# A change to a kernel

A Trainium2 kernel in raw Bass. Each change is traced through the code before it is run; then its result is given, and at the end why.

## The inputs

From the reference program:

~~~python
kernel_name = 'mk_seq_preln_d2_jaxref_r8_31c526'
~~~

The reference program's inputs, by name, type and shape:

~~~text
L0_attn_x: float32 [2, 1024, 128]
L0_attn_Wq: float32 [128, 128]
L0_attn_bq: float32 [128]
L0_attn_Wk: float32 [128, 128]
L0_attn_bk: float32 [128]
L0_attn_Wv: float32 [128, 128]
L0_attn_bv: float32 [128]
L0_attn_Wo: float32 [128, 128]
L0_attn_bo: float32 [128]
L0_ffn_w_gate: float32 [352, 128]
L0_ffn_w_up: float32 [352, 128]
L0_ffn_w_down: float32 [128, 352]
L1_attn_log_A: float32 [128, 32]
L1_attn_B_w: float32 [32, 128]
L1_attn_B_b: float32 [32]
L1_attn_C_w: float32 [32, 128]
L1_attn_C_b: float32 [32]
L1_attn_D_skip: float32 [128]
L1_attn_dt_w: float32 [128, 128]
L1_attn_dt_b: float32 [128]
L1_ffn_gate_w: float32 [128, 8]
L1_ffn_w1: float32 [8, 128, 512]
L1_ffn_b1: float32 [8, 512]
L1_ffn_w2: float32 [8, 512, 128]
L1_ffn_b2: float32 [8, 128]
~~~

## The kernel

This version passes the check below. Parts that the changes do not touch are left out, as marked.

~~~python
from contextlib import ExitStack
import numpy as np
import concourse.bass as bass
from concourse import mybir
F32 = mybir.dt.float32
BF16 = mybir.dt.bfloat16
F32R = mybir.dt.float32r
I32 = mybir.dt.int32
ALU = mybir.AluOpType
ACT = mybir.ActivationFunctionType
AX = mybir.AxisListType
P = 128
BATCH = 2
SEQ = 1024
TOKENS = BATCH * SEQ
D = 128
TILES = TOKENS // P
BANK = 512
CHUNKS = TOKENS // BANK
EPS = 1e-5
HEADS = 16
HD = D // HEADS
QUAD = 4
PASSES = BATCH * HEADS // QUAD
QC = QUAD * HD
KT = SEQ // P
PARTS = 3
PROD = PARTS * PARTS * HD
ROWS = 96
ATT_SCALE = 1.0 / float(np.sqrt(np.float32(HD)))
VW = 16
STEPS = 2 * KT
MAX_TILES = 2
SETS = 3
# ... lines 35 to 38 left out
FFN = 352
# ... lines 40 to 42 left out
NSTATE = 32
EXPERTS = 8
# ... lines 45 to 49 left out
def build_kernel(nc, i, out):
    ctx = ExitStack()
    def sb(name, shape, dt=F32):
        return ctx.enter_context(nc.sbuf_tensor(name, shape, dt))
    def sem(name):
        return ctx.enter_context(nc.semaphore(name))
    with ctx:
        ps = ctx.enter_context(nc.psum_tensor("ps", [P, 8, BANK], F32))
        x = sb("x", [P, TILES, D])
        xc = sb("xc", [P, TILES, D])
        sq = sb("sq", [P, TILES, D])
# ... lines 61 to 74 left out
        sel_b = sb("sel_b", [P, NSTATE], BF16)
        wgate = sb("wgate", [P, EXPERTS])
        b1r = sb("b1r", [EXPERTS * HT, P])
        b2 = sb("b2", [EXPERTS, D])
        tri = sb("tri", [P, EXPERTS, EXPERTS])
        ssm_t = sb("ssm_t", [P, 3, D])
        b1t = sb("b1t", [P, (EXPERTS + 2) * HT])
        b1_now = sb("b1_now", [P, 2, HT])
        phase = ExitStack()
        def sb(name, shape, dt=F32):
            return phase.enter_context(nc.sbuf_tensor(name, shape, dt))
        w4 = sb("w4", [P, 4, D])
        perm = sb("perm", [P, 2, P])
        cos = sb("cos", [P, SEQ])
        sin = sb("sin", [P, SEQ])
        rot = sb("rot", [P, 2, 3, BANK])
        rest = sb("rest", [P, 2, BANK])
        parts = sb("parts", [P, CHUNKS, PARTS, BANK], BF16)
# ... lines 93 to 98 stand in the diff
        wt = sb("wt", [P, 6, D])
        bqk = sb("bqk", [P, 2])
        bperm = sb("bperm", [P, 2, 2])
# ... lines 102 to 112 stand in the diff
        fe = sb("fe", [P, 2, QMAX])
        fblk = sb("fblk", [P, 2, 3, QMAX // QB])
        hid = sb("hid", [P, 2, QMAX])
        hid_q = sb("hid_q", [P, 2, QMAX])
        hid_t = sb("hid_t", [P, 3, BANK])
        gu = sb("gu", [P, 2, 2, QMAX])
        phase.close()
        dbx = sb("dbx", [P, RING, SEQ])
        hst = sb("hst", [P, RING, SEQ])
        cbr = sb("cbr", [P, RING, SEQ])
        hc = sb("hc", [P, RING, SEQ])
        ln_u = sb("ln_u", [P, SEQ])
        a_neg = sb("a_neg", [P, NSTATE])
        dt = sb("dt", [P, TOKENS])
        dtx = sb("dtx", [P, TOKENS])
        zt = sb("zt", [P, TOKENS])
        bc32 = sb("bc32", [P, 2, TOKENS])
        bcp = sb("bcp", [P, TOKENS], BF16)
# ... lines 131 to 136 left out
        act_t = sb("act_t", [P, 2, HT, BANK])
        act_h = sb("act_h", [P, 2, HT, BANK], F32R)
        act_l = sb("act_l", [P, 2, HT, BANK], F32R)
        gate = sb("gate", [P, 2, TOKENS])
        term = sb("term", [P, BANK])
# ... lines 142 to 151 left out
        q_dram = nc.dram_tensor("q_dram", (PASSES, 2, PARTS, QC, BANK), BF16, kind="Internal").ap()
        k_dram = nc.dram_tensor("k_dram", (PASSES, 2, PARTS, QC, BANK), BF16, kind="Internal").ap()
        o_dram = nc.dram_tensor("o_dram", (PASSES, P, SEQ), F32, kind="Internal").ap()
        c_dram = nc.dram_tensor("c_dram", (EXPERTS, TOKENS), F32, kind="Internal").ap()
        s_dram = nc.dram_tensor("s_dram", (BATCH, NSTATE, SEQ), F32, kind="Internal").ap()
        r_dram = nc.dram_tensor("r_dram", (BATCH, HEADS, SEQ), F32, kind="Internal").ap()
# ... lines 158 to 162 left out
        s_rstd = sem("s_rstd")
        s_normed = sem("s_normed")
        s_turned = sem("s_turned")
        s_xt = sem("s_xt")
        s_v1 = sem("s_v1")
        s_p1 = sem("s_p1")
        s_wt_ps = sem("s_wt_ps")
        s_wt = sem("s_wt")
        s_proj = sem("s_proj")
        s_rope_read = sem("s_rope_read")
        s_rope = sem("s_rope")
        s_part1 = sem("s_part1")
        s_rest = sem("s_rest")
        s_part2 = sem("s_part2")
        s_part3 = sem("s_part3")
        s_parts_out = [sem(f"s_parts_out{n}") for n in range(CHUNKS)]
        s_v_ps = sem("s_v_ps")
        s_v = sem("s_v")
# ... lines 181 to 186 stand in the diff
        s_nrow = [sem(f"s_nrow{n}") for n in range(2)]
        s_st = sem("s_st")
        s_exp = sem("s_exp")
        s_pv = sem("s_pv")
        s_o = sem("s_o")
        s_o_out = [sem(f"s_o_out{n}") for n in range(2)]
        s_vq = sem("s_vq")
        s_od = [sem(f"s_od{n}") for n in range(2)]
        s_num = sem("s_num")
        s_rden = sem("s_rden")
        s_ready = sem("s_ready")
        s_att = sem("s_att")
        s_y = sem("s_y")
        s_res = sem("s_res")
        s_out = sem("s_out")
        s_wf = sem("s_wf")
        s_wfz = sem("s_wfz")
        s_quant = sem("s_quant")
# ... lines 205 to 232 left out
        s_c_out = [sem(f"s_c_out{n}") for n in range(BATCH)]
# ... lines 234 to 252 left out
        s_mstep = sem("s_mstep")
# ... lines 254 to 274 left out
        def bc(ap2, n):
            return ap2.unsqueeze(2).to_broadcast([ap2.shape[0], ap2.shape[1], n])
        def abar(slot):
            return ps[:, 2 + 2 * (slot % 2):4 + 2 * (slot % 2), :].rearrange("p k t -> p (k t)")
        def norm_dve_a(k, h):
            a, b = h * TILES // 2, (h + 1) * TILES // 2
            dve_step(nc.vector.tensor_reduce(stat[:, 0, a:b], x[:, a:b, :], AX.X, ALU.add))
# ... lines 282 to 286 left out
        def norm_dve_var(k, h):
            a, b = h * TILES // 2, (h + 1) * TILES // 2
            nc.vector.wait_ge(s_squared, 2 * k + h + 1)
            nc.vector.tensor_reduce(stat[:, 2, a:b], sq[:, a:b, :], AX.X, ALU.add).then_inc(s_var, 1)
# ... lines 291 to 300 left out
        def norm_act(k, h):
# ... lines 302 to 308 left out
            nc.scalar.activation(sq[:, a:b, :], xc[:, a:b, :], ACT.Square).then_inc(s_squared, 1)
# ... lines 310 to 317 left out
        def turn_pe(k, g, bank=None):
# ... lines 319 to 322 left out
            for j in range(4):
                mm = nc.tensor.transpose(ps[:, bank, j * P:(j + 1) * P], xc[:, 4 * g + j, :], ident[:])
            mm.then_inc(s_turned, 1)
        def turn_act(k, g, bank=None):
# ... lines 327 to 330 left out
            if k == 3:
                nc.scalar.wait_ge(s_skip, BATCH)
            nc.scalar.activation(xt[:, g * BANK:(g + 1) * BANK], ps[:, bank, :], ACT.Copy).then_inc(s_xt, 1)
# ... lines 334 to 339 left out
        def quant(n, src, dst, ready, free=None, scaled=None, before_last=None):
# ... lines 341 to 344 left out
            if n >= 2:
                nc.vector.wait_ge(s_quant, n - 1)
            dve_step(nc.vector.tensor_reduce(blk[:, 0], blocks(src), AX.X, ALU.max, apply_absolute_value=True))
            dve_step(nc.vector.tensor_scalar(blk[:, 1], blk[:, 0], 1.0 / 6.0, 1e-12, ALU.mult, ALU.max))
            dve_step(nc.vector.reciprocal(blk[:, 2], blk[:, 1]))
            dve_step(nc.vector.scalar_tensor_tensor(blocks(q), blocks(src), BELOW, bc(blk[:, 2], QB), ALU.mult, ALU.mult))
            if scaled:
                scaled()
            dve_step(nc.vector.tensor_scalar(e.bitcast(I32), q.bitcast(I32), EXP_BITS, HALF_BIT,
                                             ALU.bitwise_and, ALU.bitwise_or))
            dve_step(nc.vector.tensor_scalar(e, e, 1.5, 2.0 ** 22, ALU.max, ALU.mult))
            dve_step(nc.vector.tensor_tensor(q, q, e, ALU.add))
            dve_step(nc.vector.tensor_tensor(q, q, e, ALU.subtract))
            if before_last:
                before_last()
            if free:
                nc.vector.wait_ge(*free)
            nc.vector.tensor_tensor(blocks(dst), blocks(q), bc(blk[:, 1], QB), ALU.mult).then_inc(s_quant, 1)
# ... lines 363 to 368 stand in the diff
            for h in range(2):
                sp.dma_start(x[:, 8 * h:8 * h + 8, :], xv[:, 8 * h:8 * h + 8, :]).then_inc(s_x[h], 16)
            sp.dma_start(ident[:], i["ident"]).then_inc(s_const, 16)
            for n, w in enumerate(("Wq", "Wk", "Wv", "Wo")):
                sp.dma_start(w4[:, n, :], i["L0_attn_" + w]).then_inc(s_const, 16)
            sp.dma_start(perm[:], i["perm"].rearrange("n p c -> p n c")).then_inc(s_const, 16)
            for n, b in enumerate(("bq", "bk")):
                sp.dma_start(bqk[:, n:n + 1], i["L0_attn_" + b].rearrange("(p o) -> p o", o=1)).then_inc(s_const, 16)
            sp.dma_start(cos[:], i["cos"]).then_inc(s_const, 16)
            sp.dma_start(sin[:], i["sin"]).then_inc(s_const, 16)
            for b, t in (("bv", bv_all), ("bo", bo_all)):
                sp.dma_start(t[:], i["L0_attn_" + b].rearrange("(o c) -> o c", o=1).to_broadcast([P, D])).then_inc(s_const, 16)
            sp.wait_ge(s_fill, 1)
            for n in range(SETS):
                for k, t in enumerate((qs[n], ks[n])):
                    sp.dma_start(t[PROD:ROWS].rearrange("n f (a h) t -> n (f a) (h t)", h=2), fill[:, k]).then_inc(s_set, 16)
            sp.wait_ge(s_wfz, 1)
            for n, w in enumerate(("gate", "up")):
# ... lines 387 to 392 left out
            sp.dma_start(wdt[:], i["L1_attn_dt_w"]).then_inc(s_w34, 16)
            sp.dma_start(cols[:, 0:1], col("dt_b")).then_inc(s_w34, 16)
            sp.dma_start(cols[:, 3:4], col("D_skip")).then_inc(s_w34, 16)
            for n in range(4):
                rows = slice(NSTATE * n, NSTATE * (n + 1))
                for m, w in enumerate("BC"):
                    sp.dma_start(wbc[rows, m], i[f"L1_attn_{w}_w"]).then_inc(s_w34, 16)
                    sp.dma_start(cols[rows, 1 + m:2 + m], col(w + "_b")).then_inc(s_w34, 16)
            sp.dma_start(log_a[:], i["L1_attn_log_A"]).then_inc(s_w34, 16)
            sp.dma_start(sel[:], i["sel"]).then_inc(s_w34, 16)
            sp.dma_start(wgate[:], i["L1_ffn_gate_w"]).then_inc(s_w34, 16)
            sp.dma_start(b1r[:], i["L1_ffn_b1"].rearrange("e (h p) -> (e h) p", p=P)).then_inc(s_w34, 16)
            sp.dma_start(b2[:], i["L1_ffn_b2"]).then_inc(s_w34, 16)
            sp.dma_start(tri[:], i["tri"]).then_inc(s_w34, 16)
            def store_parts(u):
                c, kind = divmod(u, 2)
                sp.wait_ge(s_part3, u + 1)
                dst = (q_dram, k_dram)[kind]
# ... lines 411 to 416 stand in the diff
                        "o n (d h) t -> (o n d) (h t)", h=QUAD).unsqueeze(1).to_broadcast([PARTS * HD, PARTS, QUAD * BANK])).then_inc(s_qk[p], 16)
                    for a in range(PARTS):
                        sp.dma_start(ks[p][HD * PARTS * a:HD * PARTS * (a + 1), f], k_dram[bass.ds(it, 1), f].rearrange(
                            "o n (d h) t -> d (o n) (h t)", h=QUAD)).then_inc(s_qk[p], 16)
                sp.dma_start(qs[p][PROD:PROD + 2], fill[0:16, 0, 0:BANK]).then_inc(s_qk[p], 16)
            def store_maxima(it, p, half):
                sp.wait_ge(s_nmax, 2 * it + half + 1)
                for z in range(4):
                    sp.dma_start(
                        qs[p][PROD:PROD + 2, half].rearrange("n h (q t) -> n (h q) t", t=P)[:, :, 32 * z:32 * z + 32],
                        nmax_t[32 * z:32 * z + 32, half, :]).then_inc(s_nrow[half], 16)
            def store_out(it, half):
                sp.wait_ge(s_o, 2 * it + half + 2)
                sp.dma_start(o_dram[bass.ds(it, 1), :, half * BANK:(half + 1) * BANK].rearrange("o r t -> (o r) t"),
                             o_sb[:, half, :]).then_inc(s_o_out[half], 16)
            for u in range(CHUNKS):
                store_parts(u)
            for n in range(CHUNKS):
# ... lines 435 to 440 stand in the diff
            for n in range(CHUNKS):
                sp.wait_ge(s_parts_out[n], 16 * QUAD * 2)
            store_maxima(0, 0, 0)
            store_maxima(0, 0, 1)
            def one_pass(it, p, more, again=None):
                if more:
                    store_maxima(it + 1, (p + 1) % SETS, 0)
# ... lines 448 to 453 stand in the diff
                    store_maxima(it + 1, (p + 1) % SETS, 1)
            def load_out(b):
                sp.wait_ge(s_o_out[0], 16 * (4 * b + 4 + 1))
                sp.wait_ge(s_o_out[1], 16 * (4 * b + 4 + 1))
                rows = o_dram[4 * b:4 * b + 4].rearrange("q (h r) t -> (q h) r t", r=32)
                sp.dma_start(den[:, b], rows[:, HD]).then_inc(s_od[b], 16)
                sp.dma_start(num[:, b * SEQ:(b + 1) * SEQ], rows[:, 0:HD]).then_inc(s_num, 16)
                sp.wait_ge(s_rden, b + 1)
                sp.dma_start(r_dram[b].rearrange("h (c t) -> (h c) t", c=P // HEADS), den[:, b]).then_inc(s_od[b], 16)
                sp.wait_ge(s_od[b], 32)
                sp.dma_start(rden[:, b], r_dram[b].unsqueeze(1).to_broadcast([HEADS, HD, SEQ])).then_inc(s_num, 16)
                sp.wait_ge(s_num, 32 * (b + 1))
                sp.sem_inc(s_ready, 1)
            with sp.Fori(0, PASSES // SETS) as r:
                for p in range(SETS):
                    one_pass(SETS * r + p, p, True, (SETS * r + p + SETS) % PASSES)
            load_out(0)
            one_pass(PASSES - 2, 0, True)
            one_pass(PASSES - 1, 1, False)
            load_out(1)
            def load_expert(e, p):
                sp.dma_start(w12[p][:, 0], i["L1_ffn_w1"][bass.ds(e, 1)].rearrange("o c h -> c (o h)")).then_inc(s_w12[p], 16)
                sp.dma_start(w12[p][:, 1].rearrange("p (t c) -> p t c", c=D),
                             i["L1_ffn_w2"][bass.ds(e, 1)].rearrange("o (t p) c -> p (o t) c", p=P)).then_inc(s_w12[p], 16)
            def load_gate(e, p):
                sp.dma_start(gate[:, p], c_dram[bass.ds(e, 1)].to_broadcast([P, TOKENS])).then_inc(s_gate[p], 16)
# ... lines 480 to 482 left out
            def load_c(b, n, slot):
                m = NSTATE * b + n
                if not (isinstance(m, int) and m < RING):
                    sp.wait_ge(s_hc, m - RING + 1)
                sp.dma_start(cbr[:, slot], s_dram[b, bass.ds(n, 1)].to_broadcast([P, SEQ])).then_inc(s_c[slot], 16)
            for b in range(BATCH):
                sp.wait_ge(s_bc, 4 * (b + 1))
                sp.dma_start(s_dram[b], bc32[0:NSTATE, 1, b * SEQ:(b + 1) * SEQ]).then_inc(s_c_out[b], 16)
# ... lines 491 to 495 left out
            for b in range(BATCH):
# ... lines 497 to 515 left out
        def _(pool):
# ... lines 517 to 523 left out
            for n in range(SETS):
# ... lines 525 to 540 left out
            def values(it, p):
                nc.gpsimd.tensor_copy(vq[p][:, :, :, 0:HD], v[:, bass.ds(it, 1)].rearrange(
                    "p o k (h d) -> p (o k) h d", d=HD)).then_inc(s_vq, 1)
            pool.wait_ge(s_v, 4)
            for p in range(SETS):
                values(p, p)
            with pool.Fori(1, PASSES // SETS) as r:
                for p in range(SETS):
                    pool.wait_ge(s_pv, STEPS * (SETS * (r - 1) + p + 1))
                    values(SETS * r + p, p)
            for p in range(PASSES % SETS):
                pool.wait_ge(s_pv, STEPS * (SETS * (PASSES // SETS - 1) + p + 1))
                values(PASSES - PASSES % SETS + p, p)
# ... lines 554 to 557 left out
            def outflow(b, n, slot, turn):
# ... lines 559 to 561 left out
                if not (isinstance(m, int) and m < RING):
                    pool.wait_ge(s_y3, m - RING + 1)
                nc.gpsimd.tensor_tensor(hc[:, slot], hst[:, slot], cbr[:, slot], ALU.mult).then_inc(s_hc, 1)
            for b in range(BATCH):
# ... lines 566 to 571 left out
            def split_weights(e, p):
                pool.wait_ge(s_w12[p], 16 * (e + 2 - p))
                nc.gpsimd.tensor_tensor(w12_h[:, p], w12[p], zero[:].unsqueeze(2).to_broadcast([P, 2, HIDDEN]),
# ... lines 575 to 577 left out
            pool.wait_ge(s_hc, BATCH * NSTATE)
            pool.wait_ge(s_skip, BATCH)
# ... lines 580 to 589 left out
        def _(act):
# ... lines 591 to 601 left out
            for u in range(2 * CHUNKS):
                b = u % 2
                act.wait_ge(s_rope, u + 1)
                if u >= CHUNKS:
                    act.wait_ge(s_parts_out[u % CHUNKS], 16 * QUAD)
# ... lines 607 to 613 left out
            def one_pass(it, first, between={}):
                for s in range(STEPS):
                    if s in between:
                        between[s]()
                    for j in range(4):
                        n = 4 * s + j
                        if j == 0 and s >= 2:
                            act.wait_ge(s_pv, STEPS * it + s - 1)
                        act.wait_ge(s_st, 4 * STEPS * it + n + 1)
                        nc.scalar.activation(prob[:, n % 8], ps[:, 4 + (first + n) % 3], ACT.Exp,
                                             scale=ATT_SCALE).then_inc(s_exp, 1)
                    if s == KT:
                        evacuate(it, 0)
                evacuate(it, 1)
            def evacuate(it, half):
                act.wait_ge(s_pv, STEPS * it + KT * (half + 1))
                act.wait_ge(s_o_out[half], 16 * (it + 1))
                nc.scalar.activation(o_sb[:, half], ps[:, 7], ACT.Copy).then_inc(s_o, 1)
            for half in range(2):
                act.sem_inc(s_o_out[half], 16)
            with act.Fori(0, PASSES // SETS) as r:
                for p in range(SETS):
                    one_pass(SETS * r + p, 4 * STEPS * p)
            one_pass(PASSES - 2, 0)
# ... lines 638 to 642 left out
            def turned_x(g, bank):
                act.wait_ge(s_turned, 4 + g + 1)
                act.wait_ge(s_v_ps, 4)
                nc.scalar.activation(xt[:, g * BANK:(g + 1) * BANK], ps[:, bank, :], ACT.Copy).then_inc(s_xt, 1)
            def turned_hidden(g):
                for j in range(3):
                    rows = min(P, FFN - j * P)
# ... lines 650 to 652 left out
                    nc.scalar.activation(hid_t[0:rows, j], ps[0:rows, 4 + j], ACT.Copy).then_inc(s_ht, 1)
            def evacuated(p):
                g, m = divmod(p, 2)
                w = slice(m * 2 * FFN, (m + 1) * 2 * FFN)
# ... lines 657 to 664 left out
            one_pass(PASSES - 1, 4 * STEPS, {
# ... lines 666 to 687 left out
            def z_projected(c):
                w = slice(c * BANK, (c + 1) * BANK)
                act.wait_ge(s_zps, 3 * c + 1)
                nc.scalar.activation(zt[:, w], ps[:, 3], ACT.Identity, bias=cols[:, 0:1]).then_inc(s_z, 1)
            def softplus_exp(b):
                w = slice(b * SEQ, (b + 1) * SEQ)
# ... lines 694 to 697 left out
            def first_parts(b):
                w = slice(b * SEQ, (b + 1) * SEQ)
                act.wait_ge(s_bc, 4 * (b + 1))
                nc.scalar.activation(bcp[:, w], bc32[:, 0, w], ACT.Copy).then_inc(s_bp, 1)
            def softplus_ln(b):
                w = slice(b * SEQ, (b + 1) * SEQ)
# ... lines 704 to 707 left out
            def second_parts(b):
                w = slice(b * SEQ, (b + 1) * SEQ)
# ... lines 710 to 723 left out
            def factors(b, n, slot):
                m = NSTATE * b + n
                if not (isinstance(m, int) and m < 2):
                    act.wait_ge(s_scan, m - 1)
                nc.scalar.activation(abar(slot), dt[:, b * SEQ:(b + 1) * SEQ], ACT.Exp,
                                     scale=a_neg[:, bass.ds(n, 1)]).then_inc(s_abar, 1)
# ... lines 730 to 732 left out
            for b in range(BATCH):
# ... lines 734 to 742 left out
            def turn_and_round(g):
                turn_act(3, g)
                nc.scalar.activation(xh[:, g * BANK:(g + 1) * BANK], ps[:, g], ACT.Copy).then_inc(s_xh, 1)
# ... lines 746 to 769 left out
            for n in range(2):
                act.wait_ge(s_combt_ps, n + 1)
                nc.scalar.activation(comb_t[:, n * SEQ:(n + 1) * SEQ].rearrange("e (g t) -> e g t", t=BANK), ps[0:EXPERTS, 4:6],
                                     ACT.Copy).then_inc(s_combt, 1)
            for c in range(CHUNKS):
                act.wait_ge(s_b2, c + 1)
                nc.scalar.activation(acc[:, c * BANK:(c + 1) * BANK], ps[:, 4 + c % 2], ACT.Copy).then_inc(s_acc, 1)
# ... lines 777 to 786 left out
        def _(dve):
# ... lines 788 to 797 left out
            for u in range(2 * CHUNKS):
                c, kind = divmod(u, 2)
                b = u % 2
                t0 = (c % 2) * BANK
                dve.wait_ge(s_proj, u + 1)
                if u >= 2:
                    dve.wait_ge(s_rest, u - 1)
                nc.vector.scalar_tensor_tensor(rot[:, b, 0], ps[:, 4 + 2 * b], bperm[:, 0, kind:kind + 1],
                                               cos[:, t0:t0 + BANK], ALU.add, ALU.mult)
                ins = nc.vector.scalar_tensor_tensor(rot[:, b, 1], ps[:, 5 + 2 * b], bperm[:, 1, kind:kind + 1],
                                                     sin[:, t0:t0 + BANK], ALU.add, ALU.mult)
                ins.then_inc(s_rope_read, 1)
                dve.wait_ge(s_rope_read, u + 1)
                nc.vector.tensor_tensor(rot[:, b, 2], rot[:, b, 0], rot[:, b, 1], ALU.add).then_inc(s_rope, 1)
            for g in range(4):
                b, k0 = divmod(4 * g, KT)
                dve.wait_ge(s_v_ps, g + 1)
                for j in range(4):
                    ins = nc.vector.tensor_tensor(v[:, 4 * b:4 * b + 4, k0 + j, :],
                                                  ps[:, g, j * P:(j + 1) * P].rearrange("p (q c) -> p q c", c=QC),
                                                  bv_all[:].rearrange("p (q c) -> p q c", c=QC), ALU.add)
                ins.then_inc(s_v, 1)
# ... lines 820 to 835 stand in the diff
            with dve.Fori(1, PASSES - 1) as it:
                maxima(it)
            def inverse_denominators(b):
                dve.wait_ge(s_od[b], 16)
                nc.vector.reciprocal(den[:, b], den[:, b]).then_inc(s_rden, 1)
            def attention_out(b):
                w = slice(b * SEQ, (b + 1) * SEQ)
                dve.wait_ge(s_ready, b + 1)
                nc.vector.tensor_tensor(num[:, w], num[:, w], rden[:, b], ALU.mult).then_inc(s_att, 1)
                for g in (2 * b, 2 * b + 1):
                    dve_step(nc.vector.tensor_tensor(x[:, 4 * g:4 * g + 4, :], x[:, 4 * g:4 * g + 4, :],
                                                     bo_all[:].unsqueeze(1).to_broadcast([P, 4, D]), ALU.add))
                    dve.wait_ge(s_y, g + 1)
                    nc.vector.tensor_tensor(x[:, 4 * g:4 * g + 4, :], x[:, 4 * g:4 * g + 4, :],
                                            ps[:, 4 * b + g % 2, :].rearrange("p (t c) -> p t c", c=D), ALU.add).then_inc(s_res, 1)
            inverse_denominators(0)
            maxima(PASSES - 1)
            attention_out(0)
            dve.wait_ge(s_res, 2)
            norm_dve_a(1, 0)
            dve.wait_ge(s_qk[SETS - 1], LOADS * (PASSES // SETS + 1))
            quant(0, wf[:], wfq[:], (s_wf, 16 * 5), scaled=lambda: norm_dve_var(1, 0), before_last=lambda: norm_dve_scale(1, 0))
            quant(1, x_half(xc, 0), x_half(sq, 0), (s_normed, 3))
            def hidden(g, **order):
                for m in range(2):
                    p = 2 * g + m
                    w = slice(m * 2 * FFN, (m + 1) * 2 * FFN)
                    dve.wait_ge(s_silu, 2 * p + 2)
                    nc.vector.tensor_tensor(hid[:, g % 2, w], gu[:, g % 2, 0, w], gu[:, g % 2, 1, w],
                                            ALU.mult).then_inc(s_hid, 1)
                quant(HID_PIECE[g], hid[:, g % 2], hid_q[:, g % 2], (s_hid, 2 * g + 2), **order)
            def down(g):
                dve.wait_ge(s_down, g + 1)
                nc.vector.tensor_tensor(x[:, 4 * g:4 * g + 4, :], x[:, 4 * g:4 * g + 4, :],
                                        ps[:, 7].rearrange("p (t c) -> p t c", c=D), ALU.add).then_inc(s_res, 1)
            hidden(0, scaled=lambda: inverse_denominators(1))
            attention_out(1)
            dve.wait_ge(s_res, 4)
            norm_dve_a(1, 1)
            hidden(1, scaled=lambda: norm_dve_var(1, 1), before_last=lambda: norm_dve_scale(1, 1))
            down(0)
            quant(4, x_half(xc, 1), x_half(sq, 1), (s_normed, 4))
# ... lines 878 to 883 left out
            def bc_projected(c):
                w = slice(c * BANK, (c + 1) * BANK)
# ... lines 886 to 888 left out
            def softplus_u(b):
                w = slice(b * SEQ, (b + 1) * SEQ)
# ... lines 891 to 894 left out
            def softplus_lost(b):
                w = slice(b * SEQ, (b + 1) * SEQ)
                dve.wait_ge(s_u, b + 1)
                dve_step(nc.vector.scalar_tensor_tensor(dt[:, w], dtx[:, w], 1.0, dt[:, w], ALU.subtract, ALU.subtract))
            def softplus_dt(b):
                w = slice(b * SEQ, (b + 1) * SEQ)
# ... lines 901 to 903 left out
            def inflow_factor(b):
                w = slice(b * SEQ, (b + 1) * SEQ)
# ... lines 906 to 924 left out
            def inflow(b, n, slot):
                m = NSTATE * b + n
                dve.wait_ge(s_bb, m + 1)
                if not (isinstance(m, int) and m < RING):
                    dve.wait_ge(s_scan, m - RING + 1)
                nc.vector.tensor_tensor(dbx[:, slot].rearrange("p (k t) -> p k t", k=2),
                                        dtx[:, b * SEQ:(b + 1) * SEQ].rearrange("p (k t) -> p k t", k=2),
                                        ps[:, 0:2], ALU.mult).then_inc(s_dbx, 1)
            def scan(b, n, slot):
# ... lines 934 to 936 left out
                if not (isinstance(m, int) and m < RING):
                    dve.wait_ge(s_hc, m - RING + 1)
                nc.vector.tensor_tensor_scan(hst[:, slot], abar(slot), dbx[:, slot], 0.0, ALU.mult, ALU.add).then_inc(s_scan, 1)
            def skip(b):
                w = slice(b * SEQ, (b + 1) * SEQ)
# ... lines 942 to 953 left out
            for b in range(BATCH):
# ... lines 955 to 961 left out
                dve.wait_ge(s_dt, 2 * BATCH)
# ... lines 963 to 966 left out
                for n in range(NSTATE - RING, NSTATE):
                    if NSTATE * b + n + 1 < BATCH * NSTATE:
# ... lines 969 to 972 left out
            skip(BATCH - 1)
            norm_dve_var(3, 0)
            add_scanned(1)
            def lower_x(c):
                w = slice(c * BANK, (c + 1) * BANK)
# ... lines 978 to 984 left out
            def next_bias(e, p):
                nc.vector.tensor_scalar(b1_now[:, p], b1t[:, bass.ds(HT * e, HT)], 1.0, None, ALU.mult).then_inc(s_b1_now, 1)
# ... lines 987 to 1004 left out
            l_e = lg[:].unsqueeze(3).to_broadcast(shape)
            l_j = lg[:].unsqueeze(2).to_broadcast(shape)
            nc.vector.tensor_tensor(gt[:], l_j, l_e, ALU.is_gt)
            dve_step(nc.vector.tensor_tensor(eq[:], l_j, l_e, ALU.is_equal))
            dve_step(nc.vector.tensor_tensor(eq[:], eq[:], tri[:].unsqueeze(1).to_broadcast(shape), ALU.mult))
            dve_step(nc.vector.tensor_tensor(gt[:], gt[:], eq[:], ALU.add))
            dve_step(nc.vector.tensor_reduce(rank[:], gt[:], AX.X, ALU.add))
            nc.vector.tensor_reduce(top[:, 0], lg[:], AX.X, ALU.max)
# ... lines 1013 to 1015 left out
            dve_step(nc.vector.tensor_reduce(top[:, 1], rank[:], AX.X, ALU.add))
# ... lines 1017 to 1026 left out
            def combine(k, u):
                m = UNITS * k + u
                e, c = divmod(u, CHUNKS)
                w = slice(c * BANK, (c + 1) * BANK)
# ... lines 1031 to 1065 left out
        def _(pe):
# ... lines 1067 to 1071 left out
            for n in range(2):
                mm = nc.tensor.matmul(ps[:, 5, 2 * D + 2 * n:2 * D + 2 * n + 2], perm[:, n], bqk[:], start=True, stop=True)
            mm.then_inc(s_wt_ps, 1)
            turn_pe(0, 0)
            turn_pe(0, 1)
            pe.wait_ge(s_wt, 3)
            for u in range(2 * CHUNKS):
                if u == CHUNKS - 1:
                    turn_pe(0, 2)
                    turn_pe(0, 3)
                c, kind = divmod(u, 2)
                pe.wait_ge(s_xt, c + 1)
                if u >= 2:
                    pe.wait_ge(s_rope_read, u - 1)
                for n in range(2):
                    mm = nc.tensor.matmul(ps[:, 4 + 2 * (u % 2) + n], wt[:, 2 * kind + n, :],
                                          xt[:, c * BANK:(c + 1) * BANK], start=True, stop=True)
                mm.then_inc(s_proj, 1)
            for g in range(4):
                pe.wait_ge(s_xt, 4)
                for j in range(4):
                    t = 4 * g + j
# ... lines 1094 to 1108 stand in the diff
                    half, kt = divmod(s, KT)
# ... lines 1110 to 1125 stand in the diff
            def products(it, p, s):
                half, kt = divmod(s, KT)
                if s == 0:
                    pe.wait_ge(s_vq, it + 1)
                if kt == 0:
                    pe.wait_ge(s_o, 2 * it + half + 1)
                pe.wait_ge(s_exp, 4 * STEPS * it + 4 * s + 4)
                for j in range(QUAD):
# ... lines 1134 to 1148 stand in the diff
                    pe.wait_ge(s_exp, 4 * STEPS * PASSES)
                for g in (2 * b, 2 * b + 1):
                    for j in range(4):
                        t = 4 * g + j
                        mm = nc.tensor.matmul(ps[:, 4 * b + g % 2, j * P:(j + 1) * P], num[:, t * P:(t + 1) * P], wt[:, 5, :],
                                              start=True, stop=True)
                    mm.then_inc(s_y, 1)
            def turn_weights():
                pe.wait_ge(s_quant, 1)
                pe.wait_ge(s_res, 2)
                for n in range(2):
                    for j in range(3):
                        rows = min(P, FFN - j * P)
                        nc.tensor.transpose(ps[:, 1 + n, j * P:j * P + rows], wfq[0:rows, (3 * n + j) * D:(3 * n + j + 1) * D],
                                            ident[0:rows, 0:rows])
                for j in range(3):
                    rows = min(P, FFN - j * P)
                    mm = nc.tensor.transpose(ps[0:rows, 3, j * D:(j + 1) * D], wfq[:, 6 * D + j * P:6 * D + j * P + rows], ident[:])
                mm.then_inc(s_wft_ps, 1)
            def turn_x(g, bank):
                for j in range(4):
                    mm = nc.tensor.transpose(ps[:, bank, j * P:(j + 1) * P], sq[:, 4 * g + j, :], ident[:])
                mm.then_inc(s_turned, 1)
            def gate_up(p):
                if p % 4 == 0:
                    pe.wait_ge(s_xt, 4 + p // 2 + 2)
                for n in range(2):
                    if p:
                        pe.wait_ge(s_silu, 2 * p - 1 + n)
                    for t in range(2):
                        mm = nc.tensor.matmul(ps[:, 2 * n + t, 0:FFN], xt[:, (2 * p + t) * P:(2 * p + t + 1) * P],
                                              wgu_t[:, n, :], start=True, stop=True)
                    mm.then_inc(s_gu, 1)
            def turn_hidden(g):
                pe.wait_ge(s_quant, HID_PIECE[g] + 1)
                for j in range(3):
                    rows = min(P, FFN - j * P)
                    if g:
                        pe.wait_ge(s_ht, 3 * g - 3 + j + 1)
                    for t in range(4):
                        mm = nc.tensor.transpose(ps[0:rows, 4 + j, t * P:(t + 1) * P],
                                                 hid_q[:, g % 2, t * FFN + j * P:t * FFN + j * P + rows], ident[:])
                    mm.then_inc(s_ht_ps, 1)
            def down(g):
                pe.wait_ge(s_ht, 3 * g + 3)
                if g:
                    pe.wait_ge(s_res, 4 + g)
                else:
                    pe.wait_ge(s_o, 2 * PASSES + 1)
                for t in range(4):
                    for j in range(3):
                        rows = min(P, FFN - j * P)
                        mm = nc.tensor.matmul(ps[:, 7, t * D:(t + 1) * D], hid_t[0:rows, j, t * P:(t + 1) * P],
                                              wd_t[0:rows, j, :], start=(j == 0), stop=(j == 2))
                mm.then_inc(s_down, 1)
            def turn_first_x():
                pe.wait_ge(s_quant, 2)
# ... lines 1206 to 1212 stand in the diff
            project_out(1)
            pe.wait_ge(s_res, 4)
            turn_hidden(0)
            down(0)
            turn_hidden(1)
            down(1)
            pe.wait_ge(s_quant, X_PIECE[1] + 1)
            turn_x(2, 4)
            turn_x(3, 5)
            for p in range(4, PAIRS):
                gate_up(p)
            pe.wait_ge(s_w34, 16 * N_W34)
            pe.wait_ge(s_silu, 2 * PAIRS)
            nc.tensor.transpose(ps[:, 0, 0:D], wdt[:], ident[:])
            for n in range(2):
                nc.tensor.transpose(ps[:, 0, (n + 1) * D:(n + 2) * D], wbc[:, n], ident[:])
            nc.tensor.transpose(ps[:, 0, 3 * D:3 * D + EXPERTS * HT], b1r[:],
# ... lines 1230 to 1236 left out
            def project(c):
                pe.wait_ge(s_xt, 8 + max(c, 1) + 1)
                for n in range(3):
# ... lines 1240 to 1244 left out
                    nc.tensor.matmul(ps[:, 3 - n], ssm_t[:, n], xt[:, c * BANK:(c + 1) * BANK],
# ... lines 1246 to 1254 left out
            def rows(b, n):
                m = NSTATE * b + n
                pick = sel_b[:, bass.ds(n, 1)].to_broadcast([P, P])
                if not (isinstance(m, int) and m < 1):
                    pe.wait_ge(s_dbx, m)
                for k in range(2):
                    mm = nc.tensor.matmul(ps[:, k], pick, bcp[:, b * SEQ + k * BANK:b * SEQ + (k + 1) * BANK],
                                          start=True, stop=True)
                mm.then_inc(s_bb, 1)
            def total(b, n, slot):
                m = NSTATE * b + n
                first = isinstance(n, int) and n == 0
                last = isinstance(n, int) and n == NSTATE - 1
                pe.wait_ge(s_hc, m + 1)
                if first and b:
                    pe.wait_ge(s_skip, b)
                for k in range(2):
                    mm = nc.tensor.matmul(ps[:, 6 + k], ident[:], hc[:, slot, k * BANK:(k + 1) * BANK], start=first, stop=last)
                mm.then_inc(s_y3, 1)
# ... lines 1274 to 1277 left out
            def turn_y(b):
                pe.wait_ge(s_skip, b + 1)
                for g in (2 * b, 2 * b + 1):
                    for j in range(4):
                        t = 4 * g + j
                        mm = nc.tensor.transpose(ps[:, g, j * P:(j + 1) * P], zt[:, t * P:(t + 1) * P], ident[:])
                    mm.then_inc(s_yt, 1)
            LAG = RING - 1
            for b in range(BATCH):
                pe.wait_ge(s_bp3, b + 1)
                for n in range(RING):
                    rows(b, n)
# ... lines 1290 to 1292 left out
                with pe.Fori(1, NSTATE // RING) as k:
                    for n in range(RING):
                        rows(b, RING * k + n)
                        total(b, RING * k + n - LAG, (n + 1) % RING)
            pe.wait_ge(s_dbx, BATCH * NSTATE)
            turn_y(0)
            for n in range(LAG):
                total(BATCH - 1, NSTATE - LAG + n, (n + 1) % RING)
# ... lines 1301 to 1308 left out
            def first_product(k, u):
                m = UNITS * k + u
                e, c = divmod(u, CHUNKS)
                w = slice(c * BANK, (c + 1) * BANK)
                if c == 0:
                    pe.wait_ge(s_w_l, 2 * k + e + 1)
                for h in range(HT):
                    pe.wait_ge(s_gelu, HT * m + h + 1)
                    cols = slice(h * P, (h + 1) * P)
                    split_product(ps[:, h], w12_h[:, e, 0, cols], w12_l[:, e, 0, cols], xh[:, w], xl[:, w],
                                  True, True).then_inc(s_l1, 1)
            def second_product(k, u):
# ... lines 1321 to 1323 left out
                for h in range(HT):
                    if h % 2 == 0:
                        pe.wait_ge(s_act_l, 2 * m + h // 2 + 1)
                    cols = slice(h * D, (h + 1) * D)
                    mm = split_product(ps[:, 6 + u % 2], w12_h[:, e, 1, cols], w12_l[:, e, 1, cols],
                                       act_h[:, u % 2, h], act_l[:, u % 2, h], h == 0, h == HT - 1)
                mm.then_inc(s_l2, 1)
            def turn_back(c):
# ... lines 1332 to 1334 left out
                for j in range(4):
                    mm = nc.tensor.transpose(ps[:, 4 + c % 2, j * P:(j + 1) * P], acc[:, c * BANK + j * P:c * BANK + (j + 1) * P], ident[:])
                mm.then_inc(s_back, 1)
# ... lines 1338 to 1340 left out
            pe.wait_ge(s_scan, BATCH * NSTATE)
            for t in range(TILES):
                pe.wait_ge(s_xt, 12 + t // 4 + 1)
                mm = nc.tensor.matmul(ps[:, 4, t * EXPERTS:(t + 1) * EXPERTS], xt[:, t * P:(t + 1) * P], wgate[:],
                                      start=True, stop=True)
            mm.then_inc(s_lgps, 1)
# ... lines 1347 to 1352 left out
            for n in range(2):
                if n:
                    pe.wait_ge(s_combt, n)
                for t in range(8 * n, 8 * n + 8):
                    mm = nc.tensor.transpose(ps[0:EXPERTS, 4 + t // 4 % 2, (t % 4) * P:(t % 4 + 1) * P], comb[:, t, :], ident[:])
                mm.then_inc(s_combt_ps, 1)
            pe.wait_ge(s_combt, 2)
            for c in range(CHUNKS):
                if c >= 2:
                    pe.wait_ge(s_acc, c - 1)
                nc.tensor.matmul(ps[:, 4 + c % 2], b2[:], comb_t[:, c * BANK:(c + 1) * BANK], start=True, stop=True).then_inc(s_b2, 1)
# ... lines 1364 to 1384 left out
def constants():
    f32 = np.float32
    inv = f32(1.0) / np.power(f32(10000.0), np.arange(0, HD, 2, dtype=f32) / f32(HD)).astype(f32)
    ang = (np.arange(SEQ, dtype=f32)[:, None] * inv[None, :]).astype(f32).astype(np.float64)
    ang = np.concatenate([ang, ang], axis=-1).T
    sign = np.where(np.arange(HD) % 2 == 0, -1.0, 1.0)[:, None]
    order = np.arange(P).reshape(HEADS // QUAD, QUAD, HD).transpose(0, 2, 1).ravel()
# ... lines 1392 to 1406 left out
def kernel(**inputs):
# ... lines 1408 to 1410 left out
    arrays, aps = {}, {}
# ... lines 1412 to 1414 left out
        aps[name] = nc.dram_tensor("in_" + name, a.shape, mybir.dt.from_np(a.dtype), kind="ExternalInput").ap()
    out = nc.dram_tensor("out_x", (BATCH, SEQ, D), F32, kind="ExternalOutput").ap()
# ... lines 1417 to 1419 left out
~~~

## The check

Each version is built for the chip and then run in the instruction-level simulator with its race detector on. The run must end, and the outputs must be finite and agree with the reference within bounds. A version can fail by a data race, a semaphore race, a deadlock, NaN or inf, wrong values, a read of memory that it has not written, or a refusal by the build. The simulator fills memory that was never written with NaN and refuses most reads of bytes that still belong to an earlier tile.

## Change 1, to the kernel above

~~~diff
--- before.py
+++ after.py
@@ -93,6 +93,7 @@
         fill = sb("fill", [4 * (ROWS - PROD), 2, 2 * BANK], BF16)
         stacks = [[sb(f"{w}{n}", [ROWS, 2, QUAD, BANK], BF16) for w in ("qs", "ks")] for n in reversed(range(SETS))][::-1]
         qs, ks = ([pair[n] for pair in stacks] for n in range(2))
+        qm, km = ([sb(f"{w}{n}", [P, 2, BANK], BF16) for n in range(SETS)] for w in ("qm", "km"))
         prob = sb("prob", [P, 8, BANK])
         vq = [sb(f"vq{n}", [P, KT, QUAD, VW]) for n in range(SETS)]
         v = sb("v", [P, PASSES, KT, QC])
@@ -102,11 +103,12 @@
         bv_all = sb("bv_all", [P, D])
         bo_all = sb("bo_all", [P, D])
         nmax = sb("nmax", [P, 2, 16])
+        nmax_k = sb("nmax_k", [P, 2, 2, QUAD, 4])
         nmax_p = sb("nmax_p", [P, 32], BF16)
         nmax_t = sb("nmax_t", [P, 2, 32], BF16)
         o_sb = sb("o_sb", [P, 2, BANK])
         den = sb("den", [P, BATCH, HEADS * SEQ // P])
-        rden = sb("rden", [P, BATCH, SEQ])
+        rden = sq[:].rearrange("p (b t) c -> p b (t c)", b=BATCH)
         num = sb("num", [P, TOKENS])
         phase.close()
         fx = sb("fx", [P, 2, QMAX])
@@ -181,6 +183,7 @@
         s_fill = sem("s_fill")
         s_set = sem("s_set")
         s_qk = [sem(f"s_qk{n}") for n in range(SETS)]
+        s_qm = [sem(f"s_qm{n}") for n in range(SETS)]
         s_score = sem("s_score")
         s_max = sem("s_max")
         s_nmax = sem("s_nmax")
@@ -363,6 +366,7 @@
         N_CONST = 6 + 4 + 2
         N_W34 = 3 + 16 + 6
         LOADS = 16 * (2 * (PARTS + 1) + 1)
+        HEAD_LOADS = 16 * 4 * QUAD
         @block.sync
         def _(sp):
             xv = i["L0_attn_x"].rearrange("b (t p) c -> p (b t) c", p=P)
@@ -411,6 +415,13 @@
                 for g in range(QUAD):
                     sp.dma_start(dst[4 * (c // 2) + g, c % 2].rearrange("n c t -> c n t"),
                                  parts[QC * g:QC * g + QC, u % CHUNKS]).then_inc(s_parts_out[u % CHUNKS], 16)
+            def load_heads(it, p):
+                for f in range(2):
+                    for h in range(QUAD):
+                        q, k = (t[bass.ds(it, 1), f].rearrange("o n (d h) t -> (o n) d h t", h=QUAD)[0:2, :, h]
+                                for t in (q_dram, k_dram))
+                        sp.dma_start(qm[p][32 * h:32 * h + 32, f], q.unsqueeze(1).to_broadcast([2, 2, HD, BANK])).then_inc(s_qm[p], 16)
+                        sp.dma_start(km[p][32 * h:32 * h + 32, f], k.unsqueeze(0).to_broadcast([2, 2, HD, BANK])).then_inc(s_qm[p], 16)
             def load(it, p):
                 for f in range(2):
                     sp.dma_start(qs[p][0:PROD, f], q_dram[bass.ds(it, 1), f].rearrange(
@@ -435,6 +446,7 @@
                 sp.wait_ge(s_parts_out[n], 16 * QUAD)
             sp.wait_ge(s_set, 16 * 2 * SETS)
             for p in range(SETS):
+                load_heads(p, p)
                 load(p, p)
             for u in range(CHUNKS, 2 * CHUNKS):
                 store_parts(u)
@@ -448,6 +460,7 @@
                 store_out(it, 0)
                 if again is not None:
                     sp.wait_ge(s_pv, STEPS * (it + 1))
+                    load_heads(again, p)
                     load(again, p)
                 store_out(it, 1)
                 if more:
@@ -820,16 +833,20 @@
             def maxima(it):
                 for half in range(2):
                     for n in range(16):
-                        t = 16 * half + n
-                        dve.wait_ge(s_score, 32 * it + t + 1)
-                        nc.vector.tensor_reduce(nmax[:, half, n:n + 1], ps[:, 2 * (t % 2):2 * (t % 2) + 2, :],
-                                                AX.XY, ALU.max, negate=True).then_inc(s_max, 1)
-                    w = 2 * (2 * it + half)
+                        u = 16 * half + n
+                        qt, kk, pair = n // 4, n % 4 // 2, n % 2
+                        dve.wait_ge(s_score, 32 * it + u + 1)
+                        nc.vector.tensor_reduce(nmax_k[:, half, kk, 2 * pair:2 * pair + 2, qt], ps[:, 2 * pair:2 * pair + 2, :],
+                                                AX.X, ALU.max, negate=True).then_inc(s_max, 1)
+                    w = 3 * (2 * it + half)
                     dve.wait_ge(s_max, 32 * it + 16 * half + 16)
+                    nc.vector.tensor_tensor(nmax[:, half], nmax_k[:, half, 0].rearrange("p h q -> p (h q)"),
+                                            nmax_k[:, half, 1].rearrange("p h q -> p (h q)"), ALU.min).then_inc(s_mstep, 1)
+                    dve.wait_ge(s_mstep, w + 1)
                     nc.vector.tensor_copy(nmax_p[:, 0:16], nmax[:, half]).then_inc(s_mstep, 1)
-                    dve.wait_ge(s_mstep, w + 1)
+                    dve.wait_ge(s_mstep, w + 2)
                     nc.vector.tensor_tensor(nmax_p[:, 16:32], nmax[:, half], nmax_p[:, 0:16], ALU.subtract).then_inc(s_mstep, 1)
-                    dve.wait_ge(s_mstep, w + 2)
+                    dve.wait_ge(s_mstep, w + 3)
                     dve.wait_ge(s_nrow[half], 64 * it)
                     nc.vector.transpose(nmax_t[:, half, :], nmax_p[:]).then_inc(s_nmax, 1)
             maxima(0)
@@ -1094,15 +1111,17 @@
                     mm = nc.tensor.matmul(ps[:, g, j * P:(j + 1) * P], xt[:, t * P:(t + 1) * P], wt[:, 4, :],
                                           start=True, stop=True)
                 mm.then_inc(s_v_ps, 1)
-            def score_half(it, p, t, kk):
-                half, h, q = t // 16, t % 16 // 4, t % 4
-                if kk == 0 and not (isinstance(it, int) and it == 0 and t < 2):
-                    pe.wait_ge(s_max, 32 * it + t - 1)
-                mm = nc.tensor.matmul(ps[:, 2 * (t % 2) + kk], qs[p][:, half, h, q * P:(q + 1) * P],
-                                      ks[p][:, kk, h, :], start=True, stop=True)
-                if kk == 1:
-                    mm.then_inc(s_score, 1)
-            def one_pass(it, p, first, more, loads=None, between={}):
+            def score_pair(it, p, u):
+                half, qt, kk, pair = u // 16, u % 16 // 4, u % 4 // 2, u % 2
+                if not (isinstance(it, int) and it == 0 and u < 2):
+                    pe.wait_ge(s_max, 32 * it + u - 1)
+                for n in range(2):
+                    rows = slice(32 * (2 * pair + n), 32 * (2 * pair + n + 1))
+                    mm = nc.tensor.matmul(ps[:, 2 * pair + n], qm[p][rows, half, qt * P:(qt + 1) * P],
+                                          km[p][rows, kk, :], start=True, stop=True)
+                mm.then_inc(s_score, 1)
+            def one_pass(it, p, first, loads, more, between={}):
+                pe.wait_ge(s_qk[p], LOADS * loads)
                 for s in range(STEPS):
                     if s in between:
                         between[s]()
@@ -1110,16 +1129,15 @@
                     if kt == 0:
                         pe.wait_ge(s_nrow[half], 64 * (it + 1))
                     if more and s == 0:
-                        pe.wait_ge(s_qk[(p + 1) % SETS], LOADS * loads)
-                    todo = [(MAX_TILES * s + n // 2, n % 2) for n in range(2 * MAX_TILES)] if more else []
+                        pe.wait_ge(s_qm[(p + 1) % SETS], HEAD_LOADS * (loads + (p + 1) // SETS))
                     for j in range(QUAD):
                         n = 4 * s + j
                         if n >= 3:
                             pe.wait_ge(s_exp, 4 * STEPS * it + n - 2)
                         nc.tensor.matmul(ps[:, 4 + (first + n) % 3], ks[p][:, kt // 4, j, kt % 4 * P:(kt % 4 + 1) * P],
                                          qs[p][:, half, j, :], start=True, stop=True).then_inc(s_st, 1)
-                        for t, kk in todo[len(todo) * j // 4:len(todo) * (j + 1) // 4]:
-                            score_half(it + 1, (p + 1) % SETS, t, kk)
+                        if more and j % 2:
+                            score_pair(it + 1, (p + 1) % SETS, MAX_TILES * s + j // 2)
                         if s >= 1 and j == (QUAD - 1 if more else QUAD - 2):
                             products(it, p, s - 1)
                 products(it, p, STEPS - 1)
@@ -1134,15 +1152,14 @@
                     mm = nc.tensor.matmul(ps[32 * j:32 * j + VW, 7], vq[p][:, kt, j, :], prob[:, (4 * s + j) % 8],
                                           start=(kt == 0), stop=(kt == KT - 1))
                 mm.then_inc(s_pv, 1)
-            pe.wait_ge(s_qk[0], LOADS)
+            pe.wait_ge(s_qm[0], HEAD_LOADS)
             pe.wait_ge(s_v, 4)
-            for t in range(32):
-                score_half(0, 0, t, 0)
-                score_half(0, 0, t, 1)
+            for u in range(32):
+                score_pair(0, 0, u)
             with pe.Fori(0, PASSES // SETS) as r:
                 for p in range(SETS):
-                    one_pass(SETS * r + p, p, 4 * STEPS * p, True, r + 1 + (p + 1) // SETS)
-            one_pass(PASSES - 2, 0, 0, True, PASSES // SETS + 1)
+                    one_pass(SETS * r + p, p, 4 * STEPS * p, r + 1, True)
+            one_pass(PASSES - 2, 0, 0, PASSES // SETS + 1, True)
             def project_out(b):
                 pe.wait_ge(s_att, b + 1)
                 if b:
@@ -1206,7 +1223,7 @@
                 turn_x(0, 0)
                 pe.wait_ge(s_wft, 3)
                 turn_x(1, 1)
-            one_pass(PASSES - 1, 1, 4 * STEPS, False, between={1: lambda: project_out(0), 8: turn_weights, 12: turn_first_x})
+            one_pass(PASSES - 1, 1, 4 * STEPS, PASSES // SETS + 1, False, between={1: lambda: project_out(0), 8: turn_weights, 12: turn_first_x})
             pe.wait_ge(s_wft, 3)
             for p in range(4):
                 gate_up(p)
~~~

### Trace

1. The diff, in order.
- SBUF: `qm`, `km`, three tiles each of [P,2,BANK] BF16, placed after `qs`/`ks`. `nmax_k` is new. `rden` becomes a view of `sq`.
- Semaphores: `s_qm[0..2]`; `HEAD_LOADS = 16*4*QUAD` = 256.
- SP: `load_heads(it, p)`, called before each `load`.
- DVE `maxima`: reduces into `nmax_k`, adds a `min`; three `s_mstep` increments per half.
- PE: `score_pair` replaces `score_half`. Banks 0-3, row groups 32h. The `s_qk` wait moves to the start of `one_pass`, and `s_qm` gates scoring.
- Calls: `one_pass` takes `loads` before `more`.

2. Counts. `load_heads` issues 2·4·2 = 16 DMAs, so 256, equal to `HEAD_LOADS`. PASSES = 8. Pass 0 waits `s_qm[1]` ≥ 256; pass 2 (r=0, p=2) waits `s_qm[0]` ≥ 512, fed by the reload after pass 0; pass 5 waits `s_qm[0]` ≥ 768; pass 6 waits `s_qm[1]` ≥ 768. Set 0 loads passes 0, 3, 6 and set 1 loads 1, 4, 7, so every count is reached. `s_qk`: pass 6 waits 3·LOADS on set 0 and pass 7 waits 3·LOADS on set 1, also reached. No cycle shows.

3. Scoring layout. Is the contraction right? q rows are (a, b, d) holding q_a; k rows hold k_b. That is 2·2·8 = 32 rows, giving the sum over two parts of each. It drops the third part, but this only sets the softmax shift, which cancels between numerator and denominator. Values stay close.

4. PSUM. u=0 writes banks 0,1 from rows 0-31 and 32-63; u=1 writes banks 2,3 from rows 64-95 and 96-127. u=2 returns to banks 0,1 after `s_max` ≥ 32·it+1, the reduce of u=0. Each row group owns one bank, so different row tiles never access the same bank at the same time, which the Trainium skill's PSUM page rules out. The increment sits on the second matmul, and matmuls complete in program order. Closed.

5. Reduce. Input [P,2,512] over X gives [P,2], written to heads 2·pair and 2·pair+1 at index `qt`. The flattened `h q` order gives 4h+q, which was the old `n`. The minimum of the two negated maxima is the negated maximum. For it=0, half 1: w=3, waits 4, 5, 6; for it=7, half 1: w=45, waits 46, 47, 48. The sequence covers the `nmax` read-after-write, and `s_max` covers `nmax_k`.

6. `rden` over `sq`. Half 0: the DMA lands before `s_ready`=1 and DVE reads it for `s_att`. ACT's second Square of that half comes after the residual, and the residual waits `s_y`, which PE raises after `s_att`. Half 1: `turn_x(0,0)` and `turn_x(1,1)` read tiles 0-7 only, while the DMA writes tiles 8-15; quant 4 on that half follows `attention_out(1)`. The lines inside `norm_act` that name its waits are left out, so the printed lines do not by themselves show this order for its Square.

7. Space. 12288 + 256 − 8192 = 4352 bytes more per partition. The total cannot be formed from the printed lines.

8. New DMA shape. The q source is [2,2,8,512] with a zero step in the second dimension; the destination is 32 partitions by 512. Neighbouring loads already pair a [24,3,2048] source with 72 partitions. This one has one more dimension that does not merge. The Trainium skill does not say whether the builder takes it, so it remains a build risk only.

9. Removed wait. Formerly `pe.wait_ge(s_qk[(p + 1) % SETS], LOADS * loads)` and, in the prologue, `pe.wait_ge(s_qk[0], LOADS)` stood before the scores. What else did they order? `load` ends with `sp.dma_start(qs[p][PROD:PROD + 2], fill[0:16, 0, 0:BANK])`, counted on `s_qk[p]`. `store_maxima` writes `qs[p][PROD:PROD + 2, half]`, the same rows 72 and 73. The old chain was: `s_qk` full, scores, `s_score`, reduce, `s_nmax`, then `store_maxima`. The fill had therefore landed before the maxima were stored.

10. The new chain, pass 0. SP issues `load_heads(0,0)`, then `load(0,0)` with its fill. PE waits `s_qm[0]` ≥ 256 and `s_v`, then scores from `qm`/`km`. DVE raises `s_nmax` to 1, and SP's `sp.wait_ge(s_nmax, 1)` lets the store into `qs[0]` rows 72, 73 go. Does any wait along this path name `s_qk[0]`? SP's waits between are `s_part3` in `store_parts`, `s_parts_out` and `s_nmax`; DVE's are `s_score`, `s_max`, `s_mstep`, `s_nrow`. None does. PE's `s_qk[p]` wait comes in `one_pass(0)`, after its scores are issued, so SP's store need not follow it.

11. Steady state, pass 3. Set 0 is refilled after pass 0. During pass 2, PE waits only `s_qm[0]` ≥ 512 before scoring pass 3, and `s_qk[0]` ≥ 2·LOADS is waited at the start of pass 3. `store_maxima(3, 0, 0)` needs `s_nmax` ≥ 7, raised from scores inside pass 2. Again the zero fill and the maxima store are two writes, with no wait on `s_qk[0]` for the newer load between them. PE's earlier waits on `s_qk[0]` are for LOADS, the older load.

12. Could the shared SP queue order them? The Trainium skill's DMA page says a later DMA may finish its write before an earlier one, and that the completion semaphore is the ordering a kernel author has. Here the bytes are the same and the semaphores differ (`s_qk`, `s_nrow`). The queue alone does not close it. If the fill landed last, the shift would become zero.

13. A second place: the reload at it=5 with `again` = 0 fills `qm[2]`/`km[2]` to 768, and no printed line waits for it, while later phases reuse phase memory. `s_qk[2]` has such a wait on DVE, although `s_ready` already follows later SP DMAs. Which later tile lies there depends on `RING`, whose value is left out.

14. Weighing. Counts, banks and arithmetic hold. The lost `s_qk` edge between the fill and the maxima store is met first, in pass 0. A race detector should report it unless it counts one queue's DMAs as ordered. The build risk of step 8 is weaker. The forecast is a data race on `qs` rows 72-73.

Verdict before the run: it fails with a data race (chance of passing: 24 in 100).

### Result

The version was refused by the build.

~~~text
ValueError: Unable to balance aps with more than 3 dims for APs qm0 and q_dram with shapes [32, 1, 1, 512] and [2, 2, 8, 512]; aps [[1024, 32], [1, 1], [1, 1], [1, 512]] and [[16384, 2], [0, 2], [2048, 8], [1, 512]]
  line 1434, in kernel: build_kernel(nc, aps, out)
  line 370, in build_kernel: @block.sync
  line 449, in _: load_heads(p, p)
  line 423, in load_heads: sp.dma_start(qm[p][32 * h:32 * h + 32, f], q.unsqueeze(1).to_broadcast([2, 2, HD, BANK])).then_inc(s_qm[p], 16)
~~~

## Trying a fix

Step 8 flagged this `q_dram` source: its zero step keeps `[16384, 2]` and `[2048, 8]` apart, leaving four dimensions. Splitting `q` by part gives three. Merging `k`'s parts avoids the same slip. The patch also adds waits for the DMAs of steps 9 to 11 and 13.

~~~diff
--- before.py
+++ after.py
@@ -367,5 +367,5 @@
         N_W34 = 3 + 16 + 6
         LOADS = 16 * (2 * (PARTS + 1) + 1)
-        HEAD_LOADS = 16 * 4 * QUAD
+        HEAD_LOADS = 16 * 6 * QUAD
         @block.sync
         def _(sp):
@@ -419,8 +419,12 @@
                 for f in range(2):
                     for h in range(QUAD):
-                        q, k = (t[bass.ds(it, 1), f].rearrange("o n (d h) t -> (o n) d h t", h=QUAD)[0:2, :, h]
+                        q, k = (t[bass.ds(it, 1), f].rearrange("o n (d h) t -> (o n d) h t", h=QUAD)[0:2 * HD, h]
                                 for t in (q_dram, k_dram))
-                        sp.dma_start(qm[p][32 * h:32 * h + 32, f], q.unsqueeze(1).to_broadcast([2, 2, HD, BANK])).then_inc(s_qm[p], 16)
-                        sp.dma_start(km[p][32 * h:32 * h + 32, f], k.unsqueeze(0).to_broadcast([2, 2, HD, BANK])).then_inc(s_qm[p], 16)
+                        for a in range(2):
+                            r0 = 32 * h + 2 * HD * a
+                            sp.dma_start(qm[p][r0:r0 + 2 * HD, f],
+                                         q[HD * a:HD * (a + 1)].unsqueeze(0).to_broadcast([2, HD, BANK])).then_inc(s_qm[p], 16)
+                        sp.dma_start(km[p][32 * h:32 * h + 32, f],
+                                     k.unsqueeze(0).to_broadcast([2, 2 * HD, BANK])).then_inc(s_qm[p], 16)
             def load(it, p):
                 for f in range(2):
@@ -453,8 +457,10 @@
             for n in range(CHUNKS):
                 sp.wait_ge(s_parts_out[n], 16 * QUAD * 2)
+            sp.wait_ge(s_qk[0], LOADS)
             store_maxima(0, 0, 0)
             store_maxima(0, 0, 1)
-            def one_pass(it, p, more, again=None):
+            def one_pass(it, p, more, again=None, loads=None):
                 if more:
+                    sp.wait_ge(s_qk[(p + 1) % SETS], LOADS * loads)
                     store_maxima(it + 1, (p + 1) % SETS, 0)
                 store_out(it, 0)
@@ -480,7 +486,7 @@
             with sp.Fori(0, PASSES // SETS) as r:
                 for p in range(SETS):
-                    one_pass(SETS * r + p, p, True, (SETS * r + p + SETS) % PASSES)
+                    one_pass(SETS * r + p, p, True, (SETS * r + p + SETS) % PASSES, r + 1 + (p + 1) // SETS)
             load_out(0)
-            one_pass(PASSES - 2, 0, True)
+            one_pass(PASSES - 2, 0, True, loads=PASSES // SETS + 1)
             one_pass(PASSES - 1, 1, False)
             load_out(1)
@@ -872,4 +878,5 @@
             norm_dve_a(1, 0)
             dve.wait_ge(s_qk[SETS - 1], LOADS * (PASSES // SETS + 1))
+            dve.wait_ge(s_qm[SETS - 1], HEAD_LOADS * (PASSES // SETS + 1))
             quant(0, wf[:], wfq[:], (s_wf, 16 * 5), scaled=lambda: norm_dve_var(1, 0), before_last=lambda: norm_dve_scale(1, 0))
             quant(1, x_half(xc, 0), x_half(sq, 0), (s_normed, 3))
~~~

Each `load_heads` issues 2·4·3 = 24 DMAs, or 384, matching `HEAD_LOADS`. Row order in `qm` stays part, copy, d. SP waits for the fill on `s_qk` before each maxima store, using counts already issued, so no cycle appears. DVE waits for the third load of set 2, which is always issued. Risks are the unseen handling of the outermost zero step, the row tile at partition 96, and left-out users of `sq` or `s_mstep`. Chance of passing: 70 in 100.

The patched version passed the check.

The run confirms that the patched version builds and passes in the simulator, not run on a chip. Splitting `q` cures the refusal. No run tested alone the `s_qm` wait on DVE, or the old `k` load. The message names only `q`, and nothing printed shows "the same slip" in `k`: its parts and `d` were adjacent, so they could fold and leave three dimensions. SP now waits on `s_qk` before each maxima store; PE still scores on `s_qm` alone.

## Why change 1 failed

Adjacent dimensions fold only when the outer step equals the inner step times its count. Here 16384 = 8·2048, so parts and `d` could fold, but the zero step stood between them. The limit of three comes from the message. Before the change these rows were loaded as `(o n d)`, already folded, with the repeat beside that dimension.

On a chip. The build refuses this version, so no program exists and nothing reaches a chip.

The trace in hindsight. Step 8 reached the right operand and then dropped it: "so it remains a build risk only". It rightly said that this source has one dimension more that does not merge. What it lacked was the limit, which only the message states. Counting the dimensions of the other printed loads, such as `[24,3,2048]`, would have shown that they stay within three, which was reason to rank this risk higher. Step 14's "The build risk of step 8 is weaker" was the wrong weighing: a refusal by the build comes before any race can be reported.

Steps 9 to 12 and 14 made a data race the forecast. The build refused the version before the detector could run, so the result neither confirms nor refutes it, and the patched version orders the fill before the maxima store and so cannot show whether the detector would have reported it. The ordering argument rests on the moved `s_qk` wait and on the DMA rule: one queue does not order a later write after an earlier one. Step 12's "the shift would become zero" also assumes the contents of `fill`, whose initialisation is left out. Step 13 was right that no printed line waits for the last `s_qm[2]` load; the patched version adds that wait on DVE, but it has no part in the refusal, and whether the check needs it was not run.

To carry over. When a change adds a DMA, write out the [step, count] pairs of both its sides, leave out those of count 1 and keep an SBUF side's partition pair apart, fold only adjacent others with nonzero steps whose outer step equals the inner step times its count, and compare what is left with the message's limit of three: more than three is a warning of this refusal. A zero step between two foldable dimensions can leave four, which this builder refused against a 32-partition destination.
